# A change to a kernel

A Trainium2 kernel in Tile for eight cores. Each change is traced through the code before it is run; then its result is given, and at the end why.

## The inputs

From the reference program:

~~~python
kernel_name = 'mk_flamingo_gated_d1_seqx_r4_69a3da'
~~~

The reference program's inputs, by name, type and shape, before any split over the cores:

~~~text
x: bfloat16 [8, 256, 1024]
ctx_4096: bfloat16 [8, 256, 1024]
g_xattn: bfloat16 [1]
g_ffn: bfloat16 [1]
L0_xattn_Wt: bfloat16 [256, 256]
L0_xattn_Wp: bfloat16 [256, 256]
L0_xattn_Wg: bfloat16 [256, 256]
L0_xattn_Wz: bfloat16 [256, 32]
L0_xattn_gn_w: bfloat16 [256]
L0_xattn_gn_b: bfloat16 [256]
L0_ffn_A_w: bfloat16 [512, 1024]
L0_ffn_B_w: bfloat16 [1024, 512]
L0_ffn_Wq_w: bfloat16 [16, 1024]
L0_ffn_keys: bfloat16 [64, 16]
~~~

## The kernel

This version passes the check below. Parts that the changes do not touch are left out, as marked.

~~~python
import concourse.bass as bass
from concourse import mybir
from concourse.libnrt import PhysicalAddress, get_dma_mask_from_physical, logical_to_physical_core_id
FP32 = mybir.dt.float32
BF16 = mybir.dt.bfloat16
ACT = mybir.ActivationFunctionType
ALU = mybir.AluOpType
ET = mybir.EngineType
# ... lines 9 to 34 stand in the diff
        "x": (AX, None, None),
        "ctx_4096": (AX, None, None),
        "L0_ffn_A_w": (AX, None),
        "L0_ffn_B_w": (AX, None),
    }
def kernel(tc, ins, outs):
    nc = tc.nc
    out = outs[0]
    x_d = ins["x"][0]
    c_d = ins["ctx_4096"][0]
    v, s, g, te = nc.vector, nc.scalar, nc.gpsimd, nc.tensor
    HS = [slice(0, H), slice(H, D)]
    with tc.sbuf_pool(name="cst", bufs=1) as cp, tc.psum_pool(name="pa", bufs=7) as pa, tc.psum_pool(
        name="pw", bufs=1
    ) as pw:
        def ps(name, dt=FP32):
            return pa.tile([P, 512 if dt == FP32 else 1024], dt, name=name, tag="a")
        def sb(name, shape, dt=FP32):
            return cp.tile(shape, dt, name=name)
        def flat(t):
            return t.rearrange("p a b -> p (a b)")
        x_s = sb("x_s", [P, 2, D], BF16)
        c_s = sb("c_s", [P, 2, D], BF16)
        wt_n = sb("wt_n", [P, 2, C], BF16)
        wz_n = sb("wz_n", [P, 2, 32], BF16)
        wp_n = sb("wp_n", [P, 2, C], BF16)
        wg_n = sb("wg_n", [P, 2, C], BF16)
        a_n = sb("a_n", [80, D], BF16)
        amn = sb("amn", [80, 1])
        amb = sb("amb", [80, P], BF16)
        b_n = sb("b_n", [P, N], BF16)
# ... lines 66 to 73 stand in the diff
        wu = sb("wu", [P, H], BF16)
        ident = sb("ident", [P, P], BF16)
        identf = sb("identf", [P, P])
        grp = sb("grp", [P, P])
        dum = sb("dum", [P, 2])
# ... lines 79 to 94 stand in the diff
            g.memset(identf[:], 0.0)
            g.affine_select(out=identf[:], in_=identf[:], compare_op=ALU.not_equal, fill=1.0, base=0,
                            pattern=[[-1, P]], channel_multiplier=1)
            g.tensor_copy(out=ident[:], in_=identf[:])
            with nc.allow_non_contiguous_dma(reason="tiny"):
                g.dma_start(out=gts[:, 0:1], in_=ins["g_xattn"][:].partition_broadcast(P))
# ... lines 101 to 106 stand in the diff
            v.memset(keys_n[:, 0:64], 0.0)
            v.memset(grp[:], 0.0)
            for i in range(4):
                v.memset(grp[32 * i : 32 * i + 32, 32 * i : 32 * i + 32], 1.0 / 32.0)
            v.memset(cT[:, :, C : C + 1], 0.25)
            tiles = {}
            ops = {}
            def op(f):
                ops[f.__name__] = f
                return f
            def ev(name, dst, src):
                (s.copy if name in ON_ACT else v.tensor_copy)(out=dst, in_=src)
            def rpow(dst, src):
                g.tensor_tensor(out=dst, in0=src, in1=mhalf[:, 0 : dst.shape[1]], op=ALU.pow)
            def new(name, dt=FP32):
                tiles[name] = ps(name, dt)
                return tiles[name]
            def transp(name, n, src, rows=P, width=P):
                pt = new(name, BF16)
                for j in range(n):
                    te.transpose(pt[:, j * width : j * width + width], src(j), ident[0:width, 0:width])
                return pt
            def oct(pt):
                return pt[:].rearrange("p (a b) -> p a b", a=8)
            warm_t = pw.tile([P, H], FP32, name="warm_t", tag="w")
            def fill(n):
                for i in range(n):
                    te.matmul(warm_t[:], lhsT=wu[:, 0:P], rhs=wu[:], start=True, stop=True)
            def small(name, shape, dt=FP32):
                if name not in tiles:
                    tiles[name] = sb(name, shape, dt)
                return tiles[name]
            x1 = sb("x1", [P, 2, D], BF16)
# ... lines 140 to 155 stand in the diff
            def wzt():
                transp("wzt", 2, lambda j: wzb[:, j, :])
            @op
            def wzte():
                s.activation(out=flat(wzT[:]), in_=tiles["wzt"][:, 0:256], func=ACT.Copy, scale=32.0)
            @op
            def wc():
                pt = new("wc")
                for ct in range(2):
                    for ot in range(2):
                        te.matmul(pt[:, ct * C + ot * P : ct * C + ot * P + P],
                                  lhsT=wt_n[:, ot, ct * P : ct * P + P], rhs=wzT[:, ot, :], start=True, stop=True)
            @op
            def wce():
                ev("wce", flat(wcT_[:]), tiles["wc"][:])
            @op
            def wpp():
                transp("wpp", 4, lambda j: wp_n[:, j % 2, (j // 2) * P : (j // 2) * P + P])
            @op
            def wpTe():
                ev("wpTe", flat(wpT_[:]), tiles["wpp"][:, 0:512])
            @op
            def asum():
                if "asum" in ON_ACT:
                    s.activation(out=flat(x1[:])[0:80, 0:D], in_=a_n[:], func=ACT.Copy, scale=1.0 / D, accum_out=amn[:])
                else:
                    v.tensor_scalar(out=flat(x1[:])[0:80, 0:D], in0=a_n[:], scalar1=1.0 / D, scalar2=0.0, op0=ALU.mult,
                                    op1=ALU.add, accum_out=amn[:])
            @op
            def ac():
                v.tensor_scalar(out=amb[:], in0=wu[0:80, 0:P], scalar1=amn[:], scalar2=None, op0=ALU.subtract)
            @op
            def aS():
                pt = new("aS")
                for j in range(8):
                    te.matmul(pt[:, j * 64 : j * 64 + 64], lhsT=a_n[0:64, j * P : j * P + P], rhs=ident[0:64, 0:64],
                              start=True, stop=False)
                    te.matmul(pt[:, j * 64 : j * 64 + 64], lhsT=amb[0:64, :], rhs=ident[0:64, 0:64], start=False,
# ... lines 194 to 200 stand in the diff
                te.transpose(pt[0:80, 0:E], keys_n[:], ident[0:E, 0:E])
            @op
# ... lines 203 to 247 stand in the diff
                cc.wait_inc(cc.sems[-2], 16, acquire=[a_r[:]])
            @op
            def bS():
                transp("bS", 4, lambda j: b_n[:, j * P : j * P + P])
            @op
            def bSe():
                ev("bSe", flat(b_m[:]), tiles["bS"][:, 0:512])
            @op
            def bc3():
                cc.remote_dma_broadcast_einops(b_r[:].rearrange("p r a b -> p r (a b)"), flat(b_m[:]),
                                               remote_sem=cc.sems[-1], repeat="R p f -> S p R f")
                cc.wait_inc(cc.sems[-1], 16, acquire=[b_r[:]])
            def wcT(ct, t):
                return wcT_[:, ct, t * P : t * P + P]
            def wpT(ct, t):
                return wpT_[:, ct, t * P : t * P + P]
            wgT = sb("wgT", [P, 2, C], BF16)
            @op
            def wgp():
                transp("wgp", 4, lambda j: wg_n[:, j % 2, (j // 2) * P : (j // 2) * P + P])
            @op
            def wgTe():
                ev("wgTe", flat(wgT[:]), tiles["wgp"][:, 0:512])
            tg = sb("tg", [P, 2])
# ... lines 272 to 275 left out
            rx = sb("rx", [P, 2])
# ... lines 277 to 281 left out
            def tgop():
                s.activation(out=tg[:], in_=gts[:], func=ACT.Tanh)
            @op
            def S():
                pt = new("S")
                for t in range(2):
                    for dt in range(8):
                        te.matmul(pt[:, t : t + 1], lhsT=cT[:, dt, t * P : t * P + P], rhs=cT[:, dt, C : C + 1],
                                  start=(dt == 0), stop=(dt == 7))
            @op
            def Sse():
                v.tensor_scalar(out=cmn[:], in0=tiles["S"][:, 0:2], scalar1=4.0 / D, scalar2=None, op0=ALU.mult)
                v.tensor_copy(out=Ss[:], in_=tiles["S"][:, 0:2])
            @op
            def SSg():
                g.tensor_copy(out=SS[:, :, 0], in_=Ss[:])
                g.tensor_tensor(out=SS[:, :, 1], in0=Ss[:], in1=SS[:, :, 0], op=ALU.subtract)
            @op
# ... lines 300 to 313 stand in the diff
            @op
            def summ():
                pt = new("G")
                for k in range(2):
                    for t in range(2):
                        for ct in range(2):
                            te.matmul(pt[:, 4 * k + 2 * t : 4 * k + 2 * t + 2],
                                      lhsT=wcT(ct, t) if k else wgT[:, ct, t * P : t * P + P],
                                      rhs=SS[:, ct, :], start=(ct == 0), stop=(ct == 1))
            @op
            def suma():
                v.tensor_copy(out=flat(Gs[:]), in_=tiles["G"][:, 0:8])
            @op
            def sumb():
                v.tensor_tensor(out=G1[:], in0=Gs[:, :, 0], in1=Gs[:, :, 1], op=ALU.add)
            @op
            def sumc():
                v.tensor_scalar(out=ust[:, :, 0], in0=G1[:, 2:4], scalar1=4.0 / D, scalar2=None, op0=ALU.mult)
            at = sb("at", [P, 2])
            na = sb("na", [P, 2])
            junk = sb("junk", [P, C], BF16)
            gwh = sb("gwh", [P, 2])
            rc0 = sb("rc0", [P, 2])
            dmu = sb("dmu", [P, 2])
            sc = sb("sc", [P, 2])
            ck = sb("ck", [P, 2])
            @op
            def gates():
# ... lines 342 to 344 left out
            def gates2():
                v.tensor_scalar(out=rc0[:], in0=gnwb[:, 1, :], scalar1=tg[:, 0:1], scalar2=None, op0=ALU.mult)
                v.tensor_scalar(out=tf[:], in0=tg[:, 1:2], scalar1=2.0, scalar2=None, op0=ALU.mult)
            sq = sb("sq", [P, D], BF16)
            var = sb("var", [P, 2, 2])
            vsum = sb("vsum", [P, 2])
            r2 = sb("r2", [P, 2])
            def per_tile(t):
                tsl = slice(t * P, t * P + P)
                T = str(t)
                x1T = sb("x1T" + T, [P, 8, P], BF16)
                zg = sb("zg" + T, [P, N], BF16)
                zT = sb("zT" + T, [P, 4, P], BF16)
                y = sb("y" + T, [P, D], BF16)
                tiles["y" + T] = y
# ... lines 360 to 366 stand in the diff
                rs = sb("rs" + T, [P, 1])
                m8 = sb("m8" + T, [P, 16])
# ... lines 369 to 374 stand in the diff
                def o(name):
                    def deco(fn):
                        ops[name] = fn
                        return fn
                    return deco
                @o("xTp" + T)
                def _():
                    transp("xTp" + T, 8, lambda j: x_s[:, t, j * P : j * P + P])
                @o("cTp" + T)
                def _():
                    transp("cTp" + T, 8, lambda j: c_s[:, t, j * P : j * P + P])
                def half_ops(h):
                    k = T + str(h)
                    d4 = slice(4 * h, 4 * h + 4)
                    def quad(pt):
                        return pt[:, HS[h]].rearrange("p (a b) -> p a b", a=4)
                    @o("xT" + k + "e")
                    def _():
                        ev("xT" + k + "e", xT[:, d4, tsl], quad(tiles["xTp" + T]))
                    @o("cT" + k + "e")
                    def _():
                        ev("cT" + k + "e", cT[:, d4, tsl], quad(tiles["cTp" + T]))
                    @o("M" + k)
                    def _():
                        pt = new("M" + T) if h == 0 else tiles["M" + T]
                        for dt in range(4 * h, 4 * h + 4):
                            te.matmul(pt[:, 0 : C + 1], lhsT=xT[:, dt, tsl], rhs=cT[:, dt, :], start=(dt == 0),
                                      stop=(dt == 7))
# ... lines 403 to 405 left out
                def _():
                    for h in range(2):
                        v.bn_stats(out=xbn[:, t, 6 * h : 6 * h + 6], in_=x_s[:, t, HS[h]])
                @o("ag" + T)
                def _():
                    v.bn_aggr(out=xmv[:, t, :], in_=xbn[:, t, :])
                    v.tensor_scalar(out=xve[:, t : t + 1], in0=xmv[:, t, 1:2], scalar1=1e-5, scalar2=None,
                                    op0=ALU.add)
                @o("rx" + T)
                def _():
                    rpow(rx[:, t : t + 1], xve[:, t : t + 1])
                def h_ops(h):
                    @o("hc" + T + str(h))
                    def _():
                        hch, ch, xh = hc[:, t, HS[h]], c_s[:, t, HS[h]], x_s[:, t, HS[h]]
                        if "hc" + T + str(h) in ON_POOL:
                            g.tensor_tensor(out=hch, in0=ch, in1=tg[:, 0:1].to_broadcast([P, H]), op=ALU.mult)
                            g.tensor_tensor(out=hch, in0=hch, in1=xh, op=ALU.add)
                        else:
                            v.scalar_tensor_tensor(out=hch, in0=ch, scalar=tg[:, 0:1], in1=xh, op0=ALU.mult,
                                                   op1=ALU.add)
                h_ops(0)
                h_ops(1)
                @o("mh" + T)
                def _():
                    src = tiles["M" + T][:, 0 : C + 1]
                    if "mh" + T in ON_ACT:
                        s.activation(out=mh[:, t, :], in_=src, func=ACT.Identity, scale=rx[:, t : t + 1])
                    else:
                        v.tensor_scalar(out=mh[:, t, :], in0=src, scalar1=rx[:, t : t + 1], scalar2=None,
                                        op0=ALU.mult)
                def u_ops(h):
                    k = T + str(h)
                    @o("u" + k)
                    def _():
                        pt = new("u" + k)
                        for ct in range(2):
                            te.matmul(pt[:], lhsT=wcT(ct, t), rhs=c_s[:, ct, HS[h]], start=(ct == 0), stop=(ct == 1))
                    @o("usq" + k)
# ... lines 445 to 502 stand in the diff
                                           op0=ALU.mult, op1=ALU.mult, accum_out=at[:, t : t + 1])
                @o("na" + T)
                def _():
                    v.scalar_tensor_tensor(out=na[:, t : t + 1], in0=tiles["T1" + T][:, C : C + 1],
                                           scalar=G1[:, t : t + 1], in1=at[:, t : t + 1], op0=ALU.mult,
                                           op1=ALU.subtract)
                @o("gu" + T)
                def _():
                    pt = new("gp" + T)
                    te.matmul(pt[:, 0:3], lhsT=grp[:], rhs=ust[:, t, :], start=True, stop=True)
                @o("gva" + T)
                def _():
                    v.tensor_scalar(out=gjk[:], in0=tiles["gp" + T][:, 1:3], scalar1=1.0, scalar2=0.0, op0=ALU.mult,
                                    op1=ALU.add, accum_out=gus[:, 1:2])
                @o("gvb" + T)
                def _():
                    v.tensor_copy(out=gus[:, 0:1], in_=tiles["gp" + T][:, 0:1])
                @o("gvc" + T)
                def _():
                    v.scalar_tensor_tensor(out=gvr[:], in0=gus[:, 0:1], scalar=gus[:, 0:1], in1=gus[:, 1:2],
                                           op0=ALU.mult, op1=ALU.subtract)
                @o("gvd" + T)
                def _():
# ... lines 526 to 534 stand in the diff
                @o("sab" + T)
                def _():
                    v.tensor_tensor(out=aw[:], in0=ga_(), in1=gwh[:, t : t + 1], op=ALU.mult)
                @o("sac" + T)
                def _():
                    v.tensor_scalar(out=av[:], in0=av[:], scalar1=ga_(), scalar2=1e-5, op0=ALU.mult, op1=ALU.add)
                @o("rs" + T)
                def _():
                    rpow(rs[:], av[:])
                @o("sb" + T)
                def _():
                    v.tensor_tensor(out=sc[:, t : t + 1], in0=aw[:], in1=rs[:], op=ALU.mult)
                @o("rwa" + T)
                def _():
                    v.tensor_scalar(out=dmu[:, t : t + 1], in0=gus[:, 0:1], scalar1=sc[:, t : t + 1], scalar2=-1.0,
                                    op0=ALU.mult, op1=ALU.mult)
# ... lines 551 to 609 stand in the diff
                @o("vs" + T)
                def _():
                    v.scalar_tensor_tensor(out=vst, in0=var[:, t, 0:1], scalar=1e-5, in1=var[:, t, 1:2], op0=ALU.add,
                                           op1=ALU.add)
                @o("r2" + T)
                def _():
# ... lines 616 to 625 stand in the diff
                    v.max(out=m8[:, 8:16], in_=s1[:])
# ... lines 627 to 642 stand in the diff
                @o("f" + T)
                def _():
                    v.tensor_tensor(out=f[:], in0=f[:], in1=rt[:], op=ALU.mult)
                def g_ops(h):
                    k = T + str(h)
                    zsl, esl = slice(h * C, h * C + C), slice(h * 32, h * 32 + 32)
                    @o("zg" + k)
                    def _():
# ... lines 651 to 665 stand in the diff
                            pt = tiles["o" + k] if k == "00" or j else new("o" + k)
                            for nt in range(2 * j, 2 * j + 2):
                                te.matmul(pt[:], lhsT=zT[:, nt, :], rhs=b_r[:, 4 * h : 4 * h + 4, nt, :],
                                          start=(k != "00" and nt == 0), stop=(nt == 3))
                    o_part(0)
                    o_part(1)
                    if k == "00":
                        @o("res" + k)
                        def _():
                            te.matmul(new("o" + k)[:], lhsT=ident[:], rhs=x1[:, t, HS[h]], start=True, stop=False)
                    else:
                        @o("y" + k)
                        def _():
                            v.scalar_tensor_tensor(out=y[:, HS[h]], in0=tiles["o" + k][:], scalar=ck[:, t : t + 1],
                                                   in1=x1[:, t, HS[h]], op0=ALU.add, op1=ALU.add)
                    def y_part(j):
                        name = "y" + k + str(j)
                        cols = slice(h * H + j * C, h * H + j * C + C)
                        src = slice(j * C, j * C + C)
                        @o(name)
                        def _():
                            if name in ON_ACT:
                                s.activation(out=y[:, cols], in_=tiles["o" + k][:, src], func=ACT.Identity,
                                             bias=ck[:, t : t + 1])
                            else:
                                v.tensor_scalar(out=y[:, cols], in0=tiles["o" + k][:, src],
                                                scalar1=ck[:, t : t + 1], scalar2=None, op0=ALU.add)
                    if k == "00":
                        y_part(0)
                        y_part(1)
                g_ops(0)
                g_ops(1)
            per_tile(0)
# ... lines 699 to 706 stand in the diff
                    root = PhysicalAddress.from_phys(
# ... lines 708 to 728 stand in the diff
~~~

## The check

Each version is built for the chip and then run in the instruction-level simulator with its race detector on. The run must end, and the outputs must be finite and agree with the reference within bounds. A version can fail by a data race, a semaphore race, a deadlock, NaN or inf, wrong values, a read of memory that it has not written, or a refusal by the build. The simulator fills memory that was never written with NaN and refuses most reads of bytes that still belong to an earlier tile. Tile gives a tile its slot at its first write; tiles of one tag take their slots in the order in which the code first writes them, while other ready work may be reordered; a deadlock over slots is found when the kernel is built.

## Change 1, to the kernel above

~~~diff
--- before.py
+++ after.py
@@ -9,26 +9,24 @@
 P = 128
 C, D, N, E, R = 256, 1024, 512, 64, 8
 H = 512
-CHUNKS = [(0, 0, 512), (0, 512, 1024), (1, 0, 512), (1, 512, 1024)]
 AX = ("core_a", "core_b", "hbm")
 ORDER = """
-fill.5 bn0 xTp0 xTp1 xT01e bn1 xT00e cTp0 xT10e ag0 cTp1 cT00e wzbg xT11e cT10e fill.1 wpp ag1 rx0 cT01e M10
-cT11e tgop rx1 wpTe kt wzt S kte hc01 wzte wgp asum M00 Sse gates wc wgTe SSg M11 gates2 wce hc10 hc00 M01 mh1
-u01 hh0 mh0 ac summ u00 uh01 usq01 T10 uh00 hmg usq00 suma sumb RR sumc at0 gu0 RRe na0 aS gvb0 gva0 gvc0 ga0
-aSe gvd0 crx coh0 coa0 saa0 cod0 sab0 sac0 coc0 bc2 coe0 cob0 rs0 cof0 u10 cRe xRe hc11 sb0 She u11 usq10 x101
-T11 vsa0 x103 usq11 vsb0 x100 x102 Su gu1 at1 Sue xq00 vsc0 bS gvb1 na1 xq00e r20 gva1 xq03 spx0 ga1 gvc1 bSe
-mx0 gvd1 xq01 mr0 xq02 saa1 z00 xq01e my0 bc3 sac1 xq02e ms0 sab1 rs1 rt0 z01 xq03e mk0 sm0 z02 ex0 sb1 x110
-res00 rc0 bma1 z030 f0 x111 xq10 z031 zg00 xq10e xq11 zg01 xq11e zq00 z10 rwa0 bmb1 zq00e x112 var10 zq01 x113
-o000 zq01e spx1 var11 xq12 mx1 o001 mr1 rwb0 xq12e o010 vs1 y001 y000 r21 xq13 my1 o011 ms1 xq13e g0 mk1 rwa1
-z11 sm1 y01 ex1 z12 rc1 rt1 g1 z130 f1 rwb1 z131 zg10 zg11 fill.1 zq10 zq10e zq11 zq11e o100 o101 o110 y10
-o111 g2 y11 g3
+fill.5 wzbg wzt wzte cTp0 cTp1 cT01e cT00e bn0 tgop wc cT11e xTp0 cT10e hc10 xTp1 xT01e xT00e wpp bn1 xT10e
+wgp M00 wce M10 asum ag0 M01 xT11e rx0 ag1 S hc00 wpTe M11 rx1 mh0 u00 Sse wgTe mh1 SSg ac u01 ml0 usq00 hmg
+ml1 summ hc01 T1h0 usq01 suma kt T1l0 sumb sumc aS gates2 kte at0 gu0 gates qk na0 aSe bS gva0 gvb0 qke ga0
+gvc0 T1h1 bSe bc2 gvd0 T1l1 saa0 u10 sac0 at1 rs0 u11 na1 usq10 sab0 bc3 hc11 sb0 x101 usq11 x100 fill.2 xq01
+gu1 ga1 bma0 xq01e0 gvb1 xq00 gva1 xq01e1 gvc1 bmb0 xq00e0 xq00e1 gvd1 var01 saa1 fill.1 sp00 sac1 sp01 sab1
+z000 rwa0 rs1 mx0 var00 mr0 z001 sm0 my0 sb1 ms0 z010 vs0 x110 r20 z011 x111 ex0 xq10 ge0 xq10e0 xq11 rt0
+xq10e1 rc0 bma1 res00 f0 xq11e0 bmb1 zg00 z100 xq11e1 zg01 var11 zq00 sp10 zq00e zq01 sp11 var10 zq01e o000
+mx1 mr1 o001 vs1 rwb0 sm1 r21 o010 y000 y001 o011 rt1 ex1 my1 g0 rwa1 ms1 z101 ge1 y01 z110 rc1 z111 f1 zg10
+zg11 zq10 rwb1 zq10e zq11 zq11e o100 o101 o110 y10 o111 y11 g1
 """.split()
 ON_ACT = set("""
-RRe Sue aSe asum bSe cRe cT00e cT01e mh1 wce wpTe xT00e xT01e xT10e xT11e xq00e xq01e xq02e xq03e xq10e xq11e
-xq12e xq13e y000 zq00e zq11e
+aSe asum bSe cT00e cT10e cT11e mh0 mh1 wce wpTe xT00e xT10e xq00e1 xq01e0 xq01e1 xq10e0 xq10e1 xq11e0 xq11e1
+y000
 """.split())
 ON_POOL = set("""
-hc10 hc11
+hc01 hc10 hc11
 """.split())
 def input_shard_spec():
     return {
@@ -66,8 +64,9 @@
         gnwb = sb("gnwb", [P, 2, 2], BF16)
         gts = sb("gts", [P, 2], BF16)
         keys_n = sb("keys_n", [E, 80], BF16)
-        a_m = sb("a_m", [P, 512], BF16)
-        a_r = sb("a_r", [P, 8, 512], BF16)
+        a_m = sb("a_m", [P, 576], BF16)
+        a_r = sb("a_r", [P, 8, 576], BF16)
+        wq_n = sb("wq_n", [80, P], BF16)
         b_m = sb("b_m", [P, 4, P], BF16)
         b_r = sb("b_r", [P, 8, 4, P], BF16)
         recv = sb("recv", [P, 8, 2, D], BF16)
@@ -79,16 +78,20 @@
         mhalf = sb("mhalf", [P, 2])
         xT = sb("xT", [P, 8, C], BF16)
         cT = sb("cT", [P, 8, C + 1], BF16)
-        with tc.collective(replica_groups=[list(range(8))], shared_outs=[a_r[:], b_r[:], recv[:]], sems=4 * len(CHUNKS) + 2) as cc, tc.manual_schedule():
+        with tc.collective(replica_groups=[list(range(8))], shared_outs=[a_r[:], b_r[:], recv[:]], sems=18) as cc, tc.manual_schedule():
             dma = nc.sync.dma_start
-            for t in range(2):
-                dma(out=x_s[:, t, :], in_=x_d[t * P : (t + 1) * P, :])
-            for t in range(2):
-                dma(out=c_s[:, t, :], in_=c_d[t * P : (t + 1) * P, :])
-            for dst, nm in ((wz_n, "Wz"), (wt_n, "Wt"), (wp_n, "Wp"), (wg_n, "Wg")):
+            def load(dst, nm):
                 dma(out=dst[:], in_=ins["L0_xattn_" + nm][:].rearrange("(t p) c -> p t c", p=P))
+            load(wz_n, "Wz")
+            load(wt_n, "Wt")
+            for dst, src in ((c_s, c_d), (x_s, x_d)):
+                for t in range(2):
+                    dma(out=dst[:, t, :], in_=src[t * P : (t + 1) * P, :])
+            load(wp_n, "Wp")
+            load(wg_n, "Wg")
             dma(out=a_n[0:64, :], in_=ins["L0_ffn_A_w"][:])
             dma(out=b_n[:], in_=ins["L0_ffn_B_w"][:])
+            pid = g.partition_id()
             v.memset(wu[:], 0.0)
             v.memset(dum[:], 0.0)
             s.activation(out=dum[:], in_=dum[:], func=ACT.Exp)
@@ -101,6 +104,7 @@
                 g.dma_start(out=gts[:, 1:2], in_=ins["g_ffn"][:].partition_broadcast(P))
                 g.dma_start(out=keys_n[:, 64:80], in_=ins["L0_ffn_keys"][:])
                 g.dma_start(out=a_n[64:80, :], in_=ins["L0_ffn_Wq_w"][:])
+                g.dma_start(out=wq_n[64:80, :], in_=ins["L0_ffn_Wq_w"][:, bass.ds(pid * P, P)])
                 g.dma_start(out=gnwb[:, 0, :], in_=ins["L0_xattn_gn_w"][:].rearrange("(t p) -> p t", p=P))
                 g.dma_start(out=gnwb[:, 1, :], in_=ins["L0_xattn_gn_b"][:].rearrange("(t p) -> p t", p=P))
             v.memset(mhalf[:], -0.5)
@@ -140,16 +144,12 @@
             wzb = sb("wzb", [P, 2, P], BF16)
             wzT = sb("wzT", [P, 2, P], BF16)
             wcT_ = sb("wcT_", [P, 2, C], BF16)
-            wpT_ = sb("wpT_", [P, 2, C])
+            wpT_ = sb("wpT_", [P, 2, C], BF16)
             keysT = sb("keysT", [80, E], BF16)
-            wR = sb("wR", [P, 8, E], BF16)
-            cRs = sb("cRs", [P, 2, E], BF16)
-            Sh = sb("Sh", [P, 2, E])
-            Sus = sb("Sus", [P, 2, E])
             @op
             def wzbg():
                 for ot in range(2):
-                    g.tensor_tensor(out=wzb[:, ot, :].rearrange("p (a b) -> p a b", a=4),
+                    v.tensor_tensor(out=wzb[:, ot, :].rearrange("p (a b) -> p a b", a=4),
                                     in0=grp[:].rearrange("p (a b) -> p a b", a=4),
                                     in1=wz_n[:, ot, :].unsqueeze(1).to_broadcast([P, 4, 32]), op=ALU.mult)
             @op
@@ -194,7 +194,7 @@
                               stop=True)
             @op
             def aSe():
-                ev("aSe", a_m[:], tiles["aS"][:, 0:512])
+                ev("aSe", a_m[:, 0:512], tiles["aS"][:, 0:512])
             @op
             def kt():
                 pt = new("kt", BF16)
@@ -203,45 +203,13 @@
             def kte():
                 ev("kte", keysT[64:80, :], tiles["kt"][64:80, 0:E])
             @op
-            def RR():
-                pt = new("RR")
-                for dt in range(8):
-                    te.matmul(pt[:, dt * E : dt * E + E], lhsT=a_n[64:80, dt * P : dt * P + P], rhs=keysT[64:80, :],
-                              start=True, stop=False)
-                    te.matmul(pt[:, dt * E : dt * E + E], lhsT=amb[64:80, :], rhs=keysT[64:80, :], start=False,
-                              stop=True)
-            @op
-            def RRe():
-                ev("RRe", flat(wR[:]), tiles["RR"][:])
-            @op
-            def crx():
-                pt = new("cx")
-                for k, src in enumerate((cT, xT)):
-                    for t in range(2):
-                        o_ = (2 * k + t) * E
-                        for dt in range(8):
-                            te.matmul(pt[:, o_ : o_ + E], lhsT=src[:, dt, t * P : t * P + P], rhs=wR[:, dt, :],
-                                      start=(dt == 0), stop=(dt == 7))
-            @op
-            def cRe():
-                ev("cRe", flat(cRs[:]), tiles["cx"][:, 0 : 2 * E])
-            @op
-            def xRe():
-                v.tensor_copy(out=flat(Sh[:]), in_=tiles["cx"][:, 2 * E : 4 * E])
-            @op
-            def She():
-                v.scalar_tensor_tensor(out=flat(Sh[:]), in0=tiles["cx"][:, 0 : 2 * E], scalar=tg[:, 0:1],
-                                       in1=flat(Sh[:]), op0=ALU.mult, op1=ALU.add)
-            @op
-            def Su():
-                pt = new("Su")
-                for t in range(2):
-                    for ct in range(2):
-                        te.matmul(pt[:, t * E : t * E + E], lhsT=wcT(ct, t), rhs=cRs[:, ct, :], start=(ct == 0),
-                                  stop=(ct == 1))
-            @op
-            def Sue():
-                ev("Sue", flat(Sus[:]), tiles["Su"][:, 0 : 2 * E])
+            def qk():
+                pt = new("qk")
+                te.matmul(pt[:, 0:E], lhsT=wq_n[64:80, :], rhs=keysT[64:80, :], start=True, stop=False)
+                te.matmul(pt[:, 0:E], lhsT=amb[64:80, :], rhs=keysT[64:80, :], start=False, stop=True)
+            @op
+            def qke():
+                ev("qke", a_m[:, 512:576], tiles["qk"][:, 0:E])
             @op
             def bc2():
                 cc.remote_dma_broadcast_einops(a_r[:], a_m[:], remote_sem=cc.sems[-2], repeat="R p f -> S p R f")
@@ -300,14 +268,11 @@
             def hmg():
                 g.tensor_scalar(out=hm[:], in0=cmn[:], scalar1=tg[:, 0:1], scalar2=None, op0=ALU.mult)
                 g.tensor_tensor(out=hm[:], in0=hm[:], in1=xmv[:, :, 0], op=ALU.add)
-            mh = sb("mh", [P, 2, C + 1])
+            mh = sb("mh", [P, 2, C + 1], BF16)
+            ml = sb("ml", [P, 2, C + 1], BF16)
             hc = sb("hc", [P, 2, D], BF16)
             ujk = sb("ujk", [P, H], BF16)
-            ujk2 = sb("ujk2", [P, H], BF16)
             ust = sb("ust", [P, 2, 3])
-            uh = sb("uh", [P, 2])
-            hh = sb("hh", [P, 1])
-            co = sb("co", [P, 4])
             nb = sb("nb", [P, 2])
             Gs = sb("Gs", [P, 4, 2])
             G1 = sb("G1", [P, 4])
@@ -360,7 +325,6 @@
                 gus = sb("gus" + T, [P, 2])
                 gvr = sb("gvr" + T, [P, 1])
                 gjk = sb("gjk" + T, [P, 2])
-                sp = sb("sp" + T, [P, E])
                 rt = sb("rt" + T, [P, 1])
                 av = sb("av" + T, [P, 1])
                 aw = sb("aw" + T, [P, 1])
@@ -369,6 +333,7 @@
                 s1 = sb("s1" + T, [P, E])
                 s2 = sb("s2" + T, [P, E])
                 ex = sb("ex" + T, [P, E])
+                sm = sb("sm" + T, [P, E])
                 ge = sb("ge" + T, [P, E])
                 ss = sb("ss" + T, [P, 1])
                 f = sb("f" + T, [P, 1])
@@ -445,58 +410,56 @@
                     def _():
                         s.activation(out=ujk[:], in_=tiles["u" + k][:], func=ACT.Square, scale=1.0 / 32.0,
                                      accum_out=ust[:, t, 1 + h : 2 + h])
-                    @o("uh" + k)
-                    def _():
-                        v.scalar_tensor_tensor(out=ujk2[:], in0=tiles["u" + k][:], scalar=2.0 / D,
-                                               in1=hc[:, t, HS[h]], op0=ALU.mult, op1=ALU.mult,
-                                               accum_out=uh[:, h : h + 1])
-                def q_ops(q):
-                    k = T + str(q)
-                    h = q // 2
-                    cols = slice(q * C, q * C + C)
-                    d2 = (2 * q, 2 * q + 1)
                     @o("x1" + k)
                     def _():
-                        v.scalar_tensor_tensor(out=x1[:, t, cols],
-                                               in0=tiles["u" + T + str(h)][:, (q % 2) * C : (q % 2) * C + C],
-                                               scalar=sc[:, t : t + 1], in1=hc[:, t, cols], op0=ALU.mult,
-                                               op1=ALU.add)
+                        v.scalar_tensor_tensor(out=x1[:, t, HS[h]], in0=tiles["u" + k][:], scalar=sc[:, t : t + 1],
+                                               in1=hc[:, t, HS[h]], op0=ALU.mult, op1=ALU.add)
                     @o("xq" + k)
                     def _():
-                        pt = new("xq" + T, BF16) if q == 0 else tiles["xq" + T]
-                        for j in d2:
-                            te.transpose(pt[:, j * P : j * P + P], x1[:, t, j * P : j * P + P], ident[:])
+                        transp("xq" + k, 4, lambda j: x1[:, t, (4 * h + j) * P : (4 * h + j) * P + P])
+                    def x1T_evac(i):
+                        q = 2 * h + i
+                        @o("xq" + k + "e" + str(i))
+                        def _():
+                            ev("xq" + k + "e" + str(i), flat(x1T[:, 2 * q : 2 * q + 2, :]),
+                               tiles["xq" + k][:, i * C : i * C + C])
+                    x1T_evac(0)
+                    x1T_evac(1)
                     @o("xq" + k + "e")
                     def _():
-                        ev("xq" + k + "e", flat(x1T[:, 2 * q : 2 * q + 2, :]), tiles["xq" + T][:, cols])
-                    def z_part(name, halves):
-                        @o(name)
+                        ev("xq" + k + "e", flat(x1T[:, 4 * h : 4 * h + 4, :]), tiles["xq" + k][:, 0:H])
+                    @o("sp" + k)
+                    def _():
+                        pt = new("sp" + T) if h == 0 else tiles["sp" + T]
+                        for dt in range(4 * h, 4 * h + 4):
+                            te.matmul(pt[:, 0:E], lhsT=x1T[:, dt, :], rhs=a_r[:, dt, 512:576], start=(dt == 0),
+                                      stop=(dt == 7))
+                    def z_part(c):
+                        @o("z" + k + str(c))
                         def _():
-                            for c in halves:
-                                zk = "z" + T + "ab"[c]
-                                pt = new(zk) if q == 0 else tiles[zk]
-                                for dt in d2:
-                                    te.matmul(pt[:, 0:C], lhsT=x1T[:, dt, :],
-                                              rhs=a_r[:, 4 * c : 4 * c + 4, dt * 64 : dt * 64 + 64],
-                                              start=(dt == 0), stop=(dt == 7))
-                    if q < 3:
-                        z_part("z" + k, (0, 1))
-                    else:
-                        z_part("z" + k + "0", (0,))
-                        z_part("z" + k + "1", (1,))
-                for q in range(4):
-                    q_ops(q)
-                @o("spx" + T)
-                def _():
-                    v.scalar_tensor_tensor(out=sp[:], in0=Sus[:, t, :], scalar=sc[:, t : t + 1], in1=Sh[:, t, :],
-                                           op0=ALU.mult, op1=ALU.add)
+                            zk = "z" + T + "ab"[c]
+                            pt = new(zk) if h == 0 else tiles[zk]
+                            for dt in range(4 * h, 4 * h + 4):
+                                te.matmul(pt[:, 0:C], lhsT=x1T[:, dt, :],
+                                          rhs=a_r[:, 4 * c : 4 * c + 4, dt * 64 : dt * 64 + 64],
+                                          start=(dt == 0), stop=(dt == 7))
+                    z_part(0)
+                    z_part(1)
                 u_ops(0)
                 u_ops(1)
-                @o("T1" + T)
-                def _():
-                    pt = new("T1" + T)
-                    for ct in range(2):
-                        te.matmul(pt[:, 0 : C + 1], lhsT=wpT(ct, t), rhs=mh[:, ct, :], start=(ct == 0), stop=(ct == 1))
+                @o("ml" + T)
+                def _():
+                    v.scalar_tensor_tensor(out=ml[:, t, :], in0=tiles["M" + T][:, 0 : C + 1],
+                                           scalar=rx[:, t : t + 1], in1=mh[:, t, :], op0=ALU.mult, op1=ALU.subtract)
+                def t1_ops(k, w):
+                    @o("T1" + k + T)
+                    def _():
+                        pt = new("T1" + T) if k == "h" else tiles["T1" + T]
+                        for ct in range(2):
+                            te.matmul(pt[:, 0 : C + 1], lhsT=wpT(ct, t), rhs=w[:, ct, :],
+                                      start=(k == "h" and ct == 0), stop=(k == "l" and ct == 1))
+                t1_ops("h", mh)
+                t1_ops("l", ml)
                 @o("at" + T)
                 def _():
                     v.scalar_tensor_tensor(out=junk[:], in0=tiles["T1" + T][:, 0:C], scalar=64.0, in1=wg_n[:, t, :],
@@ -526,9 +489,9 @@
                     v.tensor_scalar(out=gvr[:], in0=gvr[:], scalar1=0.0, scalar2=-0.25, op0=ALU.min, op1=ALU.mult)
                 @o("ga" + T)
                 def _():
-                    te.matmul(tiles["gp" + T][:, 4:5], lhsT=grp[:], rhs=na[:, t : t + 1], start=True, stop=True)
+                    te.matmul(new("ga" + T)[:, 0:1], lhsT=grp[:], rhs=na[:, t : t + 1], start=True, stop=True)
                 def ga_():
-                    return tiles["gp" + T][:, 4:5]
+                    return tiles["ga" + T][:, 0:1]
                 @o("saa" + T)
                 def _():
                     v.tensor_tensor(out=av[:], in0=ga_(), in1=gvr[:], op=ALU.mult)
@@ -551,59 +514,23 @@
                 @o("rwb" + T)
                 def _():
                     v.tensor_tensor(out=ck[:, t : t + 1], in0=dmu[:, t : t + 1], in1=rc0[:, t : t + 1], op=ALU.add)
-                @o("hh" + T)
-                def _():
-                    s.activation(out=sq[:], in_=hc[:, t, :], func=ACT.Square, scale=1.0 / 32.0, accum_out=hh[:])
                 um = ust[:, t, 0:1]
                 hmt = hm[:, t : t + 1]
-                @o("coa" + T)
-                def _():
-                    v.tensor_tensor(out=co[:, 0:1], in0=ust[:, t, 1:2], in1=ust[:, t, 2:3], op=ALU.add)
-                @o("cob" + T)
-                def _():
-                    v.tensor_tensor(out=co[:, 1:2], in0=uh[:, 0:1], in1=uh[:, 1:2], op=ALU.add)
-                @o("coh" + T)
-                def _():
-                    v.tensor_scalar(out=co[:, 2:3], in0=hh[:], scalar1=1e-5, scalar2=None, op0=ALU.add)
-                @o("coc" + T)
-                def _():
-                    v.scalar_tensor_tensor(out=co[:, 2:3], in0=hmt, scalar=hmt, in1=co[:, 2:3], op0=ALU.mult,
-                                           op1=ALU.subtract)
-                @o("cod" + T)
-                def _():
-                    v.tensor_scalar(out=co[:, 3:4], in0=um, scalar1=hmt, scalar2=2.0, op0=ALU.mult, op1=ALU.mult)
-                @o("coe" + T)
-                def _():
-                    v.scalar_tensor_tensor(out=co[:, 0:1], in0=um, scalar=um, in1=co[:, 0:1], op0=ALU.mult,
-                                           op1=ALU.subtract)
-                @o("cof" + T)
-                def _():
-                    v.tensor_tensor(out=co[:, 1:2], in0=co[:, 3:4], in1=co[:, 1:2], op=ALU.subtract)
                 @o("bma" + T)
                 def _():
-                    v.scalar_tensor_tensor(out=nb[:, 0:1], in0=um, scalar=sc[:, t : t + 1], in1=hmt, op0=ALU.mult,
+                    v.scalar_tensor_tensor(out=nb[:, t : t + 1], in0=um, scalar=sc[:, t : t + 1], in1=hmt, op0=ALU.mult,
                                            op1=ALU.add)
                 @o("bmb" + T)
                 def _():
-                    v.tensor_scalar(out=nb[:, 1:2], in0=nb[:, 0:1], scalar1=-1.0 / 32.0, scalar2=None, op0=ALU.mult)
+                    v.tensor_scalar(out=nb[:, t : t + 1], in0=nb[:, t : t + 1], scalar1=-1.0 / 32.0, scalar2=None, op0=ALU.mult)
                 def var_ops(h):
                     @o("var" + T + str(h))
                     def _():
                         s.activation(out=sq[:, HS[h]], in_=x1[:, t, HS[h]], func=ACT.Square, scale=1.0 / 32.0,
-                                     bias=nb[:, 1:2], accum_out=var[:, t, h : h + 1])
+                                     bias=nb[:, t : t + 1], accum_out=var[:, t, h : h + 1])
                 var_ops(0)
                 var_ops(1)
-                st = sc[:, t : t + 1]
                 vst = vsum[:, t : t + 1]
-                @o("vsa" + T)
-                def _():
-                    v.tensor_scalar(out=vst, in0=co[:, 0:1], scalar1=st, scalar2=co[:, 1:2], op0=ALU.mult, op1=ALU.add)
-                @o("vsb" + T)
-                def _():
-                    v.tensor_scalar(out=vst, in0=vst, scalar1=st, scalar2=co[:, 2:3], op0=ALU.mult, op1=ALU.add)
-                @o("vsc" + T)
-                def _():
-                    v.tensor_scalar(out=vst, in0=vst, scalar1=-1.0, scalar2=1e-5, op0=ALU.mult, op1=ALU.max)
                 @o("rt" + T)
                 def _():
                     v.tensor_tensor(out=rt[:], in0=r2[:, t : t + 1], in1=tf[:], op=ALU.mult)
@@ -616,10 +543,10 @@
                     rpow(r2[:, t : t + 1], vsum[:, t : t + 1])
                 @o("mx" + T)
                 def _():
-                    v.max(out=m8[:, 0:8], in_=sp[:])
+                    v.max(out=m8[:, 0:8], in_=tiles["sp" + T][:, 0:E])
                 @o("mr" + T)
                 def _():
-                    v.match_replace(out=s1[:], in_to_replace=m8[:, 0:8], in_values=sp[:],
+                    v.match_replace(out=s1[:], in_to_replace=m8[:, 0:8], in_values=tiles["sp" + T][:, 0:E],
                                     imm_value=-3e38)
                 @o("my" + T)
                 def _():
@@ -627,16 +554,17 @@
                 @o("ms" + T)
                 def _():
                     v.match_replace(out=s2[:], in_to_replace=m8[:, 8:16], in_values=s1[:], imm_value=-3e38)
-                @o("mk" + T)
-                def _():
-                    v.tensor_scalar(out=s2[:], in0=s2[:], scalar1=-2.9e38, scalar2=-1e30, op0=ALU.is_gt, op1=ALU.mult)
                 @o("sm" + T)
                 def _():
-                    v.scalar_tensor_tensor(out=ge[:], in0=sp[:], scalar=m8[:, 0:1], in1=s2[:], op0=ALU.subtract,
-                                           op1=ALU.add)
+                    v.tensor_scalar(out=sm[:], in0=tiles["sp" + T][:, 0:E], scalar1=m8[:, 0:1], scalar2=None,
+                                    op0=ALU.subtract)
                 @o("ex" + T)
                 def _():
-                    s.activation(out=ex[:], in_=ge[:], func=ACT.Exp, scale=r2[:, t : t + 1], accum_out=ss[:])
+                    s.activation(out=ex[:], in_=sm[:], func=ACT.Exp, scale=r2[:, t : t + 1])
+                @o("ge" + T)
+                def _():
+                    v.scalar_tensor_tensor(out=ge[:], in0=s2[:], scalar=-2.9e38, in1=ex[:], op0=ALU.is_le,
+                                           op1=ALU.mult, accum_out=ss[:])
                 @o("rc" + T)
                 def _():
                     v.reciprocal(out=f[:], in_=ss[:])
@@ -651,15 +579,13 @@
                         v.scalar_tensor_tensor(
                             out=zg[:, zsl].rearrange("p (e r) -> p e r", r=R),
                             in0=tiles["z" + T + "ab"[h]][:, 0:C].rearrange("p (e r) -> p e r", r=R), scalar=f[:],
-                            in1=ex[:, esl].unsqueeze(2).to_broadcast([P, 32, R]), op0=ALU.mult, op1=ALU.mult)
+                            in1=ge[:, esl].unsqueeze(2).to_broadcast([P, 32, R]), op0=ALU.mult, op1=ALU.mult)
                     @o("zq" + k)
                     def _():
-                        pt = new("zq" + T, BF16) if h == 0 else tiles["zq" + T]
-                        for j in range(2 * h, 2 * h + 2):
-                            te.transpose(pt[:, j * P : j * P + P], zg[:, j * P : j * P + P], ident[:])
+                        transp("zq" + k, 2, lambda j: zg[:, (2 * h + j) * P : (2 * h + j) * P + P])
                     @o("zq" + k + "e")
                     def _():
-                        ev("zq" + k + "e", flat(zT[:, 2 * h : 2 * h + 2, :]), tiles["zq" + T][:, zsl])
+                        ev("zq" + k + "e", flat(zT[:, 2 * h : 2 * h + 2, :]), tiles["zq" + k][:, 0:C])
                     def o_part(j):
                         @o("o" + k + str(j))
                         def _():
@@ -699,8 +625,8 @@
             per_tile(1)
             GROUPS = [(1,), (2, 4), (3, 5), (6, 7)]
             GROUP_OF = {r: i for i, grp_ in enumerate(GROUPS) for r in grp_}
-            def gather(t, c0, c1, n):
-                rows, cols = slice(t * P, t * P + P), slice(c0, c1)
+            def gather(t, n):
+                rows = slice(t * P, t * P + P)
                 y = tiles["y" + str(t)]
                 for arm in tc.SwitchCoreId([ET.Pool, ET.SP]):
                     rank = arm.logical % 8
@@ -708,21 +634,33 @@
                         logical_to_physical_core_id(arm.logical - rank, arm.node_id_4, trn_type="TRN2"))
                     if rank:
                         mask = get_dma_mask_from_physical(arm.pa.phys, root.phys)
-                        cc.remote_dma(recv[:, rank, t, cols], y[:, cols], remote_sem=cc.sems[4 * n + GROUP_OF[rank]],
-                                      pid=root.pnc, routing_id=root.rid, dma_engine_mask=mask)
+                        for h in range(2):
+                            cc.remote_dma(recv[:, rank, t, HS[h]], y[:, HS[h]],
+                                          remote_sem=cc.sems[8 * t + 4 * h + GROUP_OF[rank]], pid=root.pnc,
+                                          routing_id=root.rid, dma_engine_mask=mask)
                     else:
-                        cc.wait_entry_barrier(synchronizes=[recv[:, :, t, cols]])
-                        dma(out=out[0, rows, cols], in_=y[:, cols])
-                        for i, ranks in enumerate(GROUPS):
+                        def own(h):
+                            dma(out=out[0, rows, HS[h]], in_=y[:, HS[h]])
+                        def others(h, i):
+                            ranks = GROUPS[i]
                             rk = slice(ranks[0], ranks[-1] + 1, max(1, ranks[-1] - ranks[0]))
-                            cc.wait_inc(cc.sems[4 * n + i], sum(16 if r < 4 else 8 for r in ranks),
-                                        acquire=[recv[:, r, t, cols] for r in ranks])
-                            dma(out=out[rk, rows, cols].rearrange("b p d -> p b d"), in_=recv[:, rk, t, cols])
-            for n, (t, c0, c1) in enumerate(CHUNKS):
-                ops["g" + str(n)] = lambda t=t, c0=c0, c1=c1, n=n: gather(t, c0, c1, n)
+                            cc.wait_inc(cc.sems[8 * t + 4 * h + i], sum(16 if r < 4 else 8 for r in ranks),
+                                        acquire=[recv[:, r, t, HS[h]] for r in ranks])
+                            dma(out=out[rk, rows, HS[h]].rearrange("b p d -> p b d"), in_=recv[:, rk, t, HS[h]])
+                        cc.wait_entry_barrier(synchronizes=[recv[:, :, t, :]])
+                        own(0)
+                        others(0, 0)
+                        others(0, 1)
+                        own(1)
+                        others(0, 2)
+                        others(0, 3)
+                        for i in range(4):
+                            others(1, i)
+            ops["g0"] = lambda: gather(0, 0)
+            ops["g1"] = lambda: gather(1, 1)
             for name in ORDER:
                 if name[0:5] == "fill.":
                     fill(int(name[5:]))
                 else:
                     ops.pop(name)()
-            assert all(n[0:2] in ("hc", "hp", "hq", "uh", "hh", "co", "bm", "va", "vs") for n in ops), ops.keys()
+            assert all(n[0:2] in ("hp", "hq", "xq") for n in ops), ops.keys()
~~~

### Trace

1. Hunks in order.
- Header: CHUNKS goes. ORDER, ON_ACT and ON_POOL are rewritten, so the PSUM tag "a" (7 slots) has a new allocation order.
- Buffers: a_m and a_r grow to 576 columns and wq_n [80, P] is new.
- Collective: sems is 18, the loads are reordered, pid is read on the Pool queue, and wq_n rows 64:80 are loaded by a dynamic slice.
- wpT_ becomes BF16, wR/cRs/Sh/Sus go, and wzbg moves to VectorE.
- aSe is narrowed. RR, crx, She and Su go; qk and qke come.
- mh becomes BF16, ml is new, and uh/hh/co go. sp leaves SBUF and sm comes.
- x1 and xq become half-wide, sp0h are matmuls, and z parts are per c. T1 splits into h and l.
- ga gets its own PSUM tile. The co* and vsa..vsc ops go, and nb is indexed by t.
- mx, mr and sm read PSUM sp, ge masks after ex, and zg reads ge. zq gets one tile per half.
- gather takes a whole tile t: g0 covers y0 and g1 covers y1, with sems 8t+4h+group.

2. PSUM slots, by running ORDER with live tiles. wzt is allocated and freed by wzte. cTp0, cTp1, wc, xTp0 and xTp1 never exceed 3 live. After wpp, wgp and M0 five are live (wc, xTp1, wpp, wgp, M0); wce frees wc and M10 makes five again. Middle: u00, u01, aS, gp0, T10, qk make six at `qk`; na0 and aSe then free two. At `u11` the live set is u00, u01, ga0, T11, u10, u11: six. At `xq00` it is u10, u11, xq01, gp1, ga1, xq00: six. Late: z0a, z0b, xq10, xq11, then o00, stay at or below four. The most is six against `bufs=7`, and every last reader stands in ORDER before an eighth tile would be needed. No slot cycle appears.

3. Semaphores. Can two streams share one? `cc.sems[8 * t + 4 * h + GROUP_OF[rank]]` runs from 0 to 8+4+3 = 15. `cc.sems[-2]` is 16 and `[-1]` is 17. With `sems=18` all are distinct. Each (t, h, group) is met by one DMA from each rank of the group, and the wait sums 16 for r < 4 and 8 otherwise, as in the old chunk wait. Groups (2, 4), (3, 5), (6, 7) give 24, 24, 16 and group (1,) gives 16. No increment reaches another wait.

4. qk path. Are all bytes read written? wq_n rows 64:80 come from the DMA with `bass.ds(pid * P, P)`, last start 7*128 = 896, ending at 1024 = D. keysT rows 64:80 come from kte, and amb from ac after asum; all precede `qk`. qke fills `a_m[:, 512:576]` and aSe fills 0:512, both before `bc2`. Rank r holds feature block r, which `a_r[:, dt, 512:576]` reads for dt = r. The amb matmul subtracts the row mean, as RR did. This is closed by those lines.

5. Statistics. gu0 reads ust[:, 0, 0:3]: column 0 from sumc, 1 and 2 from usq00 and usq01, all earlier in ORDER. gu1 follows usq10 and usq11. T1h0 opens with start and T1l0 ends with stop; `kt` between them is in another bank. ga in a bank of its own removes the second start inside gp's bank. nb[:, 0] is made by bma0 and bmb0 before var01 and var00; vs0 and r20 follow.

6. Routing. x1T for h = 0 is written by xq00e0 and xq00e1 before sp00, and for h = 1 by xq01e0 and xq01e1 before sp01. mx0, mr0, sm0 follow sp01. ex0 follows sm0 and r20; ge0 takes s2 from ms0 and ex0 and accumulates ss before rc0. `is_le` on -2.9e38 keeps the sixteen replaced entries. Every sm value is at most 0, so the unmasked exponent stays finite. VectorE takes one PSUM tensor in each of these, which the Trainium skill allows (PSUM page: at most one PSUM tensor input).

7. Tile 1's tail: rt1 follows r21, f1 follows rc1, zg10 and zg11 follow f1, rwb1 precedes y10. The gate buffers are complete.

8. Gather: who writes y before each send? `y` of tile 0 has two halves. For k = "00", y_part(0) and y_part(1) write columns 0:256 and 256:512 under names y000 and y001. For k = "01", the `else` branch registers `"y" + k` = y01, writing `y[:, HS[1]]`, columns 512:1024. No other op writes those columns.

9. Order near the send: `o010 y000 y001 o011 rt1 ex1 my1 g0 rwa1 ms1 z101 ge1 y01 z110`. g0 is executed by `ops.pop(name)()` before y01. Does g0 read the second half? On ranks 1 to 7 the loop `for h in range(2)` issues `cc.remote_dma(recv[:, rank, t, HS[h]], y[:, HS[h]], ...)` for h = 0 and h = 1. On rank 0 `own(1)` issues `dma(out=out[0, rows, HS[1]], in_=y[:, HS[1]])`. So columns 512:1024 of y0 are read in program order before y01 has been issued.

10. Could dependency tracking mend it? Dependencies come from the access history as instructions are traced. When g0 is traced, the only writers of y0 are y000 and y001, on columns 0:512. For columns 512:1024 there is no earlier write, so no wait is made for one; y01, traced later, becomes a write after that read and is held behind it. The old code sent only columns 0:512 in its g0 and placed its g1 (tile 0, 512:1024) after y01. The merged send kept the early place.

11. What do those bytes hold? y0 is a tile of its own in a bufs=1 pool, under its own name, and nothing else writes it. Its columns 512:1024 are never written at that moment, thus NaN fill. g1 stands after y10 and y11, so tile 1 is whole.

12. Weighing. Slots, semaphores, the qk shard and routing order held. The fault in steps 8 to 11 is on every schedule: g0 on every core reads half of y0 before any write. The first failure expected is that read of never-written memory; NaN in the output's rows 0:128, columns 512:1024 would be the same fault met later.

Verdict before the run: it reads memory that it has not written, or goes out of bounds (chance of passing: 4 in 100).

### Result

The version read memory that it had not written, or went out of bounds.

~~~text
concourse.bass_interp.WorkerFailure: Worker process crashed during simulation: 2 (exit code 1), 3 (exit code 1), 4 (exit code 1), 5 (exit code 1), 6 (exit code 1), 7 (exit code 1), 8 (exit code 1)
Worker 2 raised RuntimeError: Attempt to read data for sbuf tensor y0_211 (id: 73) accessed memory that's uninitialized
(The other workers' errors are in this exception's `raised`, and on stderr.)
~~~

## Trying a fix

Steps 8 to 11 found it: the message's `y0_211` is tile 0's `y0`, and `g0` sends its columns 512:1024 before `y01` writes them. The repair places `g0` after `y01` in `ORDER`; `g1` already follows `y10` and `y11`.

~~~diff
--- before.py
+++ after.py
@@ -19,5 +19,5 @@
 z000 rwa0 rs1 mx0 var00 mr0 z001 sm0 my0 sb1 ms0 z010 vs0 x110 r20 z011 x111 ex0 xq10 ge0 xq10e0 xq11 rt0
 xq10e1 rc0 bma1 res00 f0 xq11e0 bmb1 zg00 z100 xq11e1 zg01 var11 zq00 sp10 zq00e zq01 sp11 var10 zq01e o000
-mx1 mr1 o001 vs1 rwb0 sm1 r21 o010 y000 y001 o011 rt1 ex1 my1 g0 rwa1 ms1 z101 ge1 y01 z110 rc1 z111 f1 zg10
+mx1 mr1 o001 vs1 rwb0 sm1 r21 o010 y000 y001 o011 rt1 ex1 my1 rwa1 ms1 z101 ge1 y01 g0 z110 rc1 z111 f1 zg10
 zg11 zq10 rwb1 zq10e zq11 zq11e o100 o101 o110 y10 o111 y11 g1
 """.split()
~~~

With `y000`, `y001` and `y01` all traced before `g0`, both halves of `y0` have a writer for every send and for `own(1)` to wait on. The move touches no PSUM tile and no semaphore count, and still keeps one gather per tile. The remaining risk is a fault that the crash hid, in the gather's counts on rank 0 or in the values of the new score path. It weighs little, since those lines read consistently. Chance of passing: 87 in 100.

The patched version passed the check.

The run confirms that with `g0` after `y01` the patched version builds, ends and agrees with the reference; it was not run on a chip. The patch cures the fault. It gives up the early place in `ORDER` of the send of columns 0:512, which now also stands behind `y01` there. A gather split by half, with only the first half early, would keep that. No hunk was tested alone, the qk shard and the semaphore layout included.

## Why change 1 failed

The deciding rule comes from the code and the message: a read of columns issued ahead of their only writer has no earlier write to wait for, and the simulator, which refuses most such reads, refused this one.

The kernel before the change was protected by its chunks: its `g0` sent columns 0:512 and its `g1` stood after `y01`.

A chip would be harmed (not run): leftover SBUF bytes would be sent into half of tile 0's output.

The trace in hindsight. The forecast before the first run was right, and by the real cause. Steps 8 to 10 decided it. Recounted: six PSUM tiles at `qk`, `u11` and `xq00`; semaphore indices up to 15, with 16 and 17 for the broadcasts; waits of 16, 24, 24 and 16. Step 2's late count of "at or below four" leaves out `z001`, where u10, u11, sp0, z0a and z0b make five; its maximum of six stands. Step 4's "Rank r holds feature block r" rests on `partition_id` matching the rank, which no printed line states. The failing run settles the `y0` read on worker 2, whose error is printed; six more workers crashed, and their errors are not shown. A deadlock over slots is found when the kernel is built, and this version reached the simulator, so it had none. The run does not settle the semaphores or the routing values. The patched version passed with the same PSUM order, semaphore layout and routing lines, and no second fault showed in the check.

To carry over. When sends of part of a buffer are merged into one larger send and the operation list is reordered, find for each column range sent its writer, and check that it stands before the send in the list.
